# A change to a kernel

A Trainium2 kernel in raw Bass. Each change is traced through the code before it is run; then its result is given, and at the end why.

## The inputs

From the reference program:

~~~python
kernel_name = 'mk_seq_postln_d1_jaxref_r8_3d1109'
~~~

The reference program's inputs, by name, type and shape:

~~~text
L0_attn_x: float32 [4, 256, 256]
L0_attn_w_in: float32 [1280, 256]
L0_attn_w_out: float32 [256, 256]
L0_ffn_gate_w: float32 [64, 256]
L0_ffn_experts_w1: float32 [64, 176, 256]
L0_ffn_experts_w2: float32 [64, 256, 176]
L0_ffn_shared_gate_up: float32 [704, 256]
L0_ffn_shared_down: float32 [256, 352]
~~~

## The kernel

This version passes the check below. Parts that the changes do not touch are left out, as marked.

~~~python
from contextlib import ExitStack
import concourse.bass as bass
from concourse import mybir
P = 128
F32 = mybir.dt.float32
BF16 = mybir.dt.bfloat16
U32 = mybir.dt.uint32
I32 = mybir.dt.int32
ALU = mybir.AluOpType
ACT = mybir.ActivationFunctionType
AX_X = mybir.AxisListType.X
B, S, D = 4, 256, 256
T = B * S
TT = T // P
TB = S // P
DC = D // P
HEADS, HD, CHUNK = 16, 16, 64
E, I, K = 64, 176, 6
IH = I // 2
SI = 2 * I
SM = [128, 128, 96]
RMS_EPS, LN_EPS = 1.1920928955078125e-07, 1e-5
RMAX = T // P
NTILE = RMAX * E
MT = E
XW = D + E
U = 8
LAG = 6
MAGIC = 12582912.0
C_ID, C_TRI, C_ONE, C_IOTA, C_TOK = 0, 128, 256, 384, 448
C_HS, C_JM, C_TWO, C_EPS, C_RMS, C_PAD = 456, 488, 489, 490, 491, 492
C_HX = C_PAD + P
C_END = C_HX + 2 * P
QA, QK, QV, QQ, QG = 3, 1, 2, 0, 4
def build(nc, x_tok, x_t, w_in, w_out, gate, w1, w2, gu, down, const, out):
    x1_dram = nc.dram_tensor("x1_rows", [T + P, XW], F32).ap()
    table_dram = nc.dram_tensor("slot_tokens", [NTILE, P], F32).ap()
    sum_dram = [nc.dram_tensor(f"sum{i}", [T + P, D], F32).ap() for i in range(2)]
    with ExitStack() as ctx:
        def sb(name, shape, dt=F32):
            return ctx.enter_context(nc.sbuf_tensor(name, shape, dt))
        def sem(name):
            return ctx.enter_context(nc.semaphore(name))
        bank = [ctx.enter_context(nc.psum_tensor(f"bank{i}", [P, 512], F32)) for i in range(8)]
        cst = sb("cst", [P, C_END])
# ... lines 46 to 50 left out
        guw = sb("guw", [P, DC, 2 * SI])
        downw = sb("downw", [P, 3, D])
        tri = sb("tri", [P, P], BF16)
        ones = sb("ones", [P, P], BF16)
        half = sb("half", [P, S])
        zero = sb("zero", [P, NTILE])
        W = DC * S
        shared_mem = sb("shared_mem", [P, max(18 * W, U * (3 * D + I))])
        (av0, av1, kk0, kk1, vv0, vv1, qq0, qq1, gg0, gg1, sq, first, carry, pref, rp, wk, st, yT) = [
            shared_mem[:, i * W:(i + 1) * W] for i in range(18)]
        av, kk, vv, qq, gg = (av0, av1), (kk0, kk1), (vv0, vv1), (qq0, qq1), (gg0, gg1)
# ... lines 62 to 65 left out
        mv = sb("mv", [P, TB, 2])
        ve = sb("ve", [P, TB])
        rstd = sb("rstd", [P, TB])
        x1 = sb("x1", [P, TT, D])
        x1T = sb("x1T", [P, DC, T])
# ... lines 71 to 93 left out
        tidf = sb("tidf", [MT, 1])
# ... lines 95 to 97 left out
        over_slots = sb("over_slots", [MT, P])
        gidx = sb("gidx", [P, E], U32)
        over_gidx = sb("over_gidx", [P, MT], U32)
        gcur = sb("gcur", [P, U], U32)
        sg = [sb(f"sg{i}", [P, 512]) for i in range(2)]
        hsh = sb("hsh", [P, 3, T])
        w1r = sb("w1r", [P, U, DC * I])
# ... lines 105 to 110 left out
        loaded = [sem(f"loaded{i}") for i in range(9)]
        LX, LXT, LWIN, LWOUT, LGATE, LGU, LDN, LCST, LDN2 = range(9)
        proj_ready = sem("proj_ready")
        evac = sem("evac")
# ... lines 115 to 118 left out
        qscale_used = sem("qscale_used")
        y_ready = sem("y_ready")
        attn_ready = sem("attn_ready")
        attn_used = sem("attn_used")
        var_ready = sem("var_ready")
        rstd_ready = sem("rstd_ready")
        x1_ready = sem("x1_ready")
        x1_stored = sem("x1_stored")
        x1t_ready = sem("x1t_ready")
        x1t_copied = sem("x1t_copied")
# ... lines 129 to 133 left out
        scattered = sem("scattered")
        zero_ready = sem("zero_ready")
        table_zeroed = sem("table_zeroed")
        half_ready = sem("half_ready")
        tri_ready = sem("tri_ready")
        exp_ready = sem("exp_ready")
        sh_gu_ready = sem("sh_gu_ready")
        sh_silu_ready = sem("sh_silu_ready")
        sh_h_ready = sem("sh_h_ready")
        sh_y_ready = sem("sh_y_ready")
        sh_y_used = sem("sh_y_used")
        cnt_ready = sem("cnt_ready")
        tid_ready = sem("tid_ready")
        trow_ready = sem("trow_ready")
# ... lines 148 to 151 left out
        gcur_ready = sem("gcur_ready")
        pool_turn = sem("pool_turn")
# ... lines 154 to 160 left out
        added = [sem(f"added{u}") for u in range(U)]
# ... lines 162 to 185 left out
        y_copied = sem("y_copied")
# ... lines 187 to 191 left out
        def wait_from(eng, s, base, off):
            if isinstance(base, int) and base + off <= 0:
                return
            eng.wait_ge(s, base + off)
        block = ctx.enter_context(nc.Block())
        @block.sync
        def _(sp):
            sp.dma_start(xT[:], x_t.rearrange("(c p) t -> p c t", p=P)).then_inc(loaded[LXT], 16)
            sp.dma_start(win[:], w_in.rearrange("(c p) n -> p c n", p=P)).then_inc(loaded[LWIN], 16)
            sp.dma_start(cst[:], const).then_inc(loaded[LCST], 16)
            sp.dma_start(wout[:], w_out.rearrange("(c p) n -> p c n", p=P)).then_inc(loaded[LWOUT], 16)
            sp.dma_start(xtok[:], x_tok.rearrange("(t p) d -> p t d", p=P)).then_inc(loaded[LX], 16)
            sp.dma_start(gatew[:], gate.rearrange("(c p) n -> p c n", p=P)).then_inc(loaded[LGATE], 16)
            sp.wait_ge(loaded[LCST], 16)
            sp.dma_start(table_dram.rearrange("(n p) c -> p n c", p=P),
                         cst[:, None, C_PAD:C_PAD + P].broadcast_to([P, NTILE // P, P])).then_inc(table_zeroed, 16)
            sp.wait_ge(zero_ready, 1)
            sp.dma_start(x1_dram[T:T + P, :], zero[:, 0:XW]).then_inc(pads_stored, 16)
            sp.dma_start(sum_dram[0][T:T + P, :], zero[:, 0:D]).then_inc(pads_stored, 16)
            sp.dma_start(sum_dram[1].rearrange("(n p) d -> p n d", p=P),
                         zero[:, None, 0:D].broadcast_to([P, TT + 1, D])).then_inc(pads_stored, 16)
            sp.dma_start(guw[:], gu.rearrange("(c p) n -> p c n", p=P)).then_inc(loaded[LGU], 16)
            sp.dma_start(downw[:, 0:2, :], down[0:2 * P].rearrange("(c p) n -> p c n", p=P)).then_inc(loaded[LDN], 16)
            sp.dma_start(downw[0:SM[2], 2, :], down[2 * P:SI]).then_inc(loaded[LDN2], 16)
            def load_weights(u, expert):
                sp.dma_start(w1r[:, u, :], w1[bass.ds(expert * P, P), :]).then_inc(w_ready[u], 16)
                sp.dma_start(w2r[:, u, :], w2[bass.ds(expert * IH, IH), :]).then_inc(w_ready[u], 16)
            for j in range(U):
                load_weights(j, j)
            for b in range(B):
                sp.wait_ge(x1_ready, b + 1)
                sp.dma_start(x1_dram[b * S:(b + 1) * S, 0:D].rearrange("(t p) d -> p t d", p=P),
                             x1[:, b * TB:(b + 1) * TB, :]).then_inc(x1_stored, 16)
            sp.wait_ge(cw_ready, 1)
            sp.dma_start(x1_dram[0:T, D:XW].rearrange("(t p) e -> p t e", p=P), cw[:]).then_inc(cw_stored, 16)
            sp.wait_ge(scattered, 16 * TT * K)
            sp.dma_start(slots[:], table_dram[0:E, :]).then_inc(slots_loaded, 16)
            sp.wait_ge(sh_y_used, TT)
            sp.dma_start(sum_dram[0][0:T].rearrange("(t p) d -> p t d", p=P), x1[:]).then_inc(base_stored, 16)
            with sp.Fori(0, E // U - 1) as g:
                for u in range(U):
                    sp.wait_ge(ymm_ready, U * g + u + 1)
                    sp.wait_ge(w_ready[u], 32 * g + 32)
                    load_weights(u, U * g + U + u)
            over = sp.value_load(meta[0:1, MT:MT + 1], min_val=0, max_val=MT)
            with sp.If(over > 0):
                sp.wait_ge(ymm_ready, E)
                with sp.Fori(0, over) as n:
                    tile = sp.value_load(meta[0:1, bass.ds(n, 1)], min_val=E, max_val=NTILE - 1)
                    expert = sp.snap(tile % E)
                    sp.dma_start(w1r[:, 0, :], w1[bass.ds(expert * P, P), :]).then_inc(over_w, 16)
                    sp.dma_start(w2r[:, 0, :], w2[bass.ds(expert * IH, IH), :]).then_inc(over_w, 16)
                    sp.wait_ge(over_added, 16 * n + 16)
                    sp.sem_inc(sp_turn, 1)
            sp.wait_ge(routed_done, 1)
            for b in range(B):
                for dst, src in ((x1, sum_dram[0]), (xtok, sum_dram[1])):
                    sp.dma_start(dst[:, b * TB:(b + 1) * TB, :],
                                 src[b * S:(b + 1) * S].rearrange("(t p) d -> p t d", p=P)).then_inc(sum_loaded[b], 16)
            for t in range(TT):
                sp.wait_ge(fin_ready, t + 1)
                sp.dma_start(out[t * P:(t + 1) * P, :], x1[:, t, :]).then_inc(out_stored, 16)
            sp.wait_ge(out_stored, 16 * TT)
        @block.gpsimd
        def _(pool):
            nc.gpsimd.memset(zero[:], 0.0).then_inc(zero_ready, 1)
            nc.gpsimd.memset(half[:], -0.5).then_inc(half_ready, 1)
            pool.wait_ge(half_ready, 1)
            for t in range(B + 3):
                if 0 <= t - 1 < B:
                    pool.wait_ge(var_ready, t)
                    if t > 1:
                        pool.wait_ge(x1_ready, t - 1)
                    nc.gpsimd.tensor_tensor(rstd[:], ve[:], half[:, 0:TB], ALU.pow).then_inc(rstd_ready, 1)
                if 0 <= t - 3 < B:
                    b = t - 3
                    pool.wait_ge(slot_ready, b + 1)
                    if b == 0:
                        pool.wait_ge(table_zeroed, 16)
                        pool.wait_ge(loaded[LCST], 16)
                    for n in range(b * TB * K, (b + 1) * TB * K):
                        t_ = n // K
                        nc.gpsimd.indirect_dma_start(
                            table_dram.rearrange("a b -> (a b)").rearrange("(n o) -> n o", o=1),
                            bass.IndirectOffsetOnAxis(ap=slot[:, n:n + 1], axis=0),
                            cst[:, C_TOK + t_:C_TOK + t_ + 1], None).then_inc(scattered, 16)
            pool.wait_ge(gidx_ready, 1)
            pool.wait_ge(x1_stored, 16 * B)
            pool.wait_ge(cw_stored, 16)
            pool.wait_ge(pads_stored, 48)
            def gather(g, off):
                u = off % U
                if off >= U:
                    pool.wait_ge(added[u], 16 * (g + off // U))
                    pool.sem_inc(pool_turn, 1)
                nc.gpsimd.tensor_copy(gcur[:, u:u + 1], gidx[:, bass.ds(U * g + off, 1)]).then_inc(gcur_ready, 1)
                pool.wait_ge(gcur_ready, U * g + off + 1)
                pool.sem_inc(pool_turn, 1)
                nc.gpsimd.indirect_dma_start(xg[:, u, :], None, x1_dram,
                                             bass.IndirectOffsetOnAxis(ap=gcur[:, u:u + 1], axis=0)
                                             ).then_inc(xg_ready[u], 16)
            def add(g, off):
                u, before = off % U, off - 2
                if before >= 0:
                    pool.wait_ge(added[before % U], 16 * (g + before // U + 1))
                pool.wait_ge(y_copied, U * g + off + 1)
                pool.sem_inc(pool_turn, 1)
                nc.gpsimd.indirect_dma_start(sum_dram[u % 2], bass.IndirectOffsetOnAxis(ap=gcur[:, u:u + 1], axis=0),
                                             ysb[:, u, :], None, compute_op=ALU.add).then_inc(added[u], 16)
            for s in range(2 * U):
                gather(0, s)
                if s == LAG:
                    pool.wait_ge(base_stored, 16)
                if s >= LAG:
                    add(0, s - LAG)
            with pool.Fori(0, E // U - 2) as g:
                for s in range(2 * U, 3 * U):
                    gather(g, s)
                    add(g, s - LAG)
            for s in range(E, E + LAG):
                add(0, s - LAG)
            for u in range(U):
                pool.wait_ge(added[u], 16 * (E // U))
            pool.wait_ge(meta_ready, 2)
            over = pool.value_load(meta[0:1, MT:MT + 1], min_val=0, max_val=MT)
            with pool.If(over > 0):
                nc.gpsimd.indirect_dma_start(over_slots[:], None, table_dram,
                                             bass.IndirectOffsetOnAxis(ap=tidu[:, 0:1], axis=0)).then_inc(over_rows, 16)
                pool.wait_ge(over_gidx_ready, 1)
                with pool.Fori(0, over) as n:
                    nc.gpsimd.tensor_copy(gcur[:, 0:1], over_gidx[:, bass.ds(n, 1)]).then_inc(over_gcur, 1)
                    pool.wait_ge(over_gcur, n + 1)
                    pool.sem_inc(pool_turn, 1)
# ... lines 325 to 328 left out
                    nc.gpsimd.indirect_dma_start(sum_dram[0], bass.IndirectOffsetOnAxis(ap=gcur[:, 0:1], axis=0),
                                                 ysb[:, 0, :], None, compute_op=ALU.add).then_inc(over_added, 16)
                    pool.wait_ge(over_added, 16 * n + 16)
                    pool.sem_inc(pool_turn, 1)
            pool.sem_inc(routed_done, 1)
        @block.scalar
        def _(act):
            act.wait_ge(loaded[LCST], 16)
            for t in range(B + 2):
                if t < B:
                    i = t % 2
                    if t >= 2:
                        act.wait_ge(y_ready, t - 1)
                    act.wait_ge(proj_ready, 5 * t + 1)
                    nc.scalar.activation(av[i][:], bank[QA][:], ACT.Sigmoid, bias=cst[:, C_TWO:C_TWO + 1]).then_inc(evac, 1)
                    act.wait_ge(proj_ready, 5 * t + 2)
                    nc.scalar.activation(kk[i][:], bank[QK][:], ACT.Tanh).then_inc(evac, 1)
                    act.wait_ge(proj_ready, 5 * t + 3)
                    nc.scalar.activation(vv[i][:], bank[QV][:], ACT.Copy).then_inc(evac, 1)
                    act.wait_ge(proj_ready, 5 * t + 4)
                    if t > 0:
# ... lines 350 to 353 left out
                    nc.scalar.activation(gg[i][:], bank[QG][:], ACT.Sigmoid).then_inc(evac, 1)
                    act.wait_ge(sumsq_ready, t + 1)
                    if t > 0:
                        act.wait_ge(rsq_ready, t)
                    nc.scalar.activation(msq[:], bank[6][0:HEADS, 0:S], ACT.Sqrt,
                                         bias=cst[0:HEADS, C_RMS:C_RMS + 1]).then_inc(msq_ready, 1)
                if 0 <= t - 2 < B:
                    b = t - 2
                    act.wait_ge(x1t_ready, b + 1)
                    nc.scalar.activation(x1T[:, :, b * S:(b + 1) * S],
                                         bank[7][:].rearrange("p (c t) -> p c t", c=DC), ACT.Copy).then_inc(x1t_copied, 1)
            act.wait_ge(mask_ready, B)
            nc.scalar.activation(ex[:], lg[:], ACT.Exp).then_inc(exp_ready, 1)
            for n in range(6):
                m = SM[n // 2]
                act.wait_ge(sh_gu_ready, 2 * n + 1)
                if n >= 2:
                    act.wait_ge(sh_h_ready, n - 1)
                nc.scalar.activation(sg[n % 2][0:m, :], bank[n % 2][0:m, :], ACT.Silu).then_inc(sh_silu_ready, 1)
            def silu(g, off):
                u = off % U
                act.wait_ge(h_ready, U * g + off + 1)
                wait_from(act, ht_ready, U * g, off - (U - 1))
                nc.scalar.activation(hs[:, u, :], bank[2 + u % 2][:, 0:I], ACT.Silu).then_inc(silu_ready, 1)
            def weigh_y(g, off):
                u = off % U
                act.wait_ge(ymm_ready, U * g + off + 1)
                nc.scalar.activation(ysb[:, u, :], bank[6 + u % 2][:, 0:D], ACT.Copy,
                                     scale=xg[:, u, bass.ds(U * g + D + off, 1)]).then_inc(y_copied, 1)
            for s in range(2 * U):
                if s >= 1:
# ... lines 385 to 405 left out
            for t in range(TT):
                act.wait_ge(fvar_ready, t + 1)
                nc.scalar.activation(fstd[:, t:t + 1], fvar[:, t:t + 1], ACT.Sqrt,
                                     bias=cst[:, C_EPS:C_EPS + 1]).then_inc(fstd_ready, 1)
        @block.tensor
        def _(pe):
            mm, tp = nc.tensor.matmul, nc.tensor.transpose
            pe.wait_ge(loaded[LXT], 16)
            pe.wait_ge(loaded[LWIN], 16)
            for t in range(B + 3):
                if 0 <= t - 3 < B:
                    b = t - 3
                    pe.wait_ge(mask_ready, b + 1)
# ... lines 419 to 481 left out
                        last = mm(bank[6][:, c * S:(c + 1) * S], cst[0:HEADS, C_HX + c * P:C_HX + (c + 1) * P],
                                  rsq[:], start=True, stop=True)
                    last.then_inc(qscale_ready, 1)
            pe.wait_ge(rank_used, B)
            for k in range(TT):
                last = mm(bank[5][:, 0:E], ones[:], mask[:, k, :], start=(k == 0), stop=(k == TT - 1))
            last.then_inc(cnt_ready, 1)
            pe.wait_ge(loaded[LGU], 16)
            pe.wait_ge(evac, 6 * B)
            for n in range(6):
                m, half_ = SM[n // 2], n % 2
                if n >= 2:
                    pe.wait_ge(sh_h_ready, n - 1)
                for part, bk in ((0, n % 2), (1, 2 + n % 2)):
                    col = part * SI + (n // 2) * P
                    for c in range(DC):
                        last = mm(bank[bk][0:m, :], guw[:, c, col:col + m], x1T[:, c, half_ * 512:(half_ + 1) * 512],
                                  start=(c == 0), stop=(c == DC - 1))
                    last.then_inc(sh_gu_ready, 1)
                if n == 0:
                    pe.wait_ge(tid_ready, 2)
                    mm(bank[7][0:1, 0:MT], tidf[:, 0:1], cst[0:MT, C_ID:C_ID + MT],
                       start=True, stop=True).then_inc(trow_ready, 1)
            pe.wait_ge(loaded[LDN], 16)
            pe.wait_ge(loaded[LDN2], 16)
            pe.wait_ge(sh_h_ready, 6)
            pe.wait_ge(qscale_used, B)
            for t in range(TT):
                bk = 4 if t % 2 == 0 else 6
                if t >= 2:
                    pe.wait_ge(sh_y_used, t - 1)
                for n, m in enumerate(SM):
                    last = mm(bank[bk][:, 0:D], hsh[0:m, n, t * P:(t + 1) * P], downw[0:m, n, :],
                              start=(n == 0), stop=(n == 2))
                last.then_inc(sh_y_ready, 1)
            pe.wait_ge(slots_loaded, 16)
            pe.wait_ge(meta_ready, 2)
            tp(bank[7][:, 0:E], slots[:], cst[0:E, C_ID:C_ID + E]).then_inc(slots_turned, 1)
            pe.wait_ge(sh_y_used, TT)
            pe.wait_ge(gidx_ready, 1)
            def turn_x(g, off):
                u = off % U
                pe.wait_ge(xg_ready[u], 16 * (g + off // U + 1))
                wait_from(pe, xt_copied, U * g, off - 1)
                for c in range(DC):
                    last = tp(bank[u % 2][:, c * P:(c + 1) * P], xg[:, u, c * P:(c + 1) * P], ident)
                last.then_inc(xt_ready, 1)
            def up(g, off):
                u = off % U
                pe.wait_ge(w_ready[u], 32 * (g + off // U + 1))
                wait_from(pe, silu_ready, U * g, off - 1)
                pe.wait_ge(xt_copied, U * g + off + 1)
                for c in range(DC):
                    last = mm(bank[2 + u % 2][:, 0:I], xgT[:, u, c * P:(c + 1) * P],
                              w1r[:, u, c * I:(c + 1) * I], start=(c == 0), stop=(c == DC - 1))
                last.then_inc(h_ready, 1)
            def turn_h(g, off):
                u = off % U
                wait_from(pe, ht_copied, U * g, off - 1)
                pe.wait_ge(silu_ready, U * g + off + 1)
                for c in range(2):
                    last = tp(bank[4 + u % 2][0:IH, c * P:(c + 1) * P], hs[:, u, c * IH:(c + 1) * IH], ident)
                last.then_inc(ht_ready, 1)
            def down_(g, off):
                u = off % U
                wait_from(pe, y_copied, U * g, off - 1)
                pe.wait_ge(ht_copied, U * g + off + 1)
                for c in range(2):
                    last = mm(bank[6 + u % 2][:, 0:D], hT[0:IH, u, c * P:(c + 1) * P],
                              w2r[:, u, c * D:(c + 1) * D], start=(c == 0), stop=(c == 1))
                last.then_inc(ymm_ready, 1)
# ... lines 553 to 598 left out
        def _(dve):
            v = nc.vector
            steps = [0]
            def link(ins):
                steps[0] += 1
                ins.then_inc(dstep, 1)
                dve.wait_ge(dstep, steps[0])
# ... lines 606 to 608 left out
            link(v.memset(carry.rearrange(grid, c=DC, s=CHUNK)[:, :, 0, 0:1], 0.0))
            dve.wait_ge(loaded[LCST], 16)
            v.tensor_copy(tri[:], cst[:, C_TRI:C_TRI + P]).then_inc(tri_ready, 1)
            v.tensor_copy(ones[:], cst[:, C_ONE:C_ONE + P]).then_inc(tri_ready, 1)
            def recurrence(b):
                i = b % 2
                a, k_, v_, q_, g_ = av[i], kk[i], vv[i], qq[i], gg[i]
                starts = a[:].rearrange("p (n s) -> p n s", s=CHUNK)[:, :, 0]
                dve.wait_ge(evac, 6 * b + 1)
                link(v.tensor_scalar(a[:], a[:], 0.6, 0.9995, ALU.max, ALU.min))
                link(v.tensor_copy(first.rearrange("p (n s) -> p n s", s=CHUNK)[:, :, 0], starts))
                link(v.memset(starts, 0.0))
                link(v.tensor_tensor_scan(pref, a[:], first, 0.0, ALU.mult, ALU.add))
                link(v.tensor_scalar(rp, pref, 1e-6, None, ALU.max))
                link(v.reciprocal(rp, rp))
                dve.wait_ge(evac, 6 * b + 3)
                link(v.tensor_tensor(wk, k_[:], v_[:], ALU.mult))
                link(v.tensor_tensor(wk, wk, rp, ALU.mult))
                link(v.tensor_copy(carry.rearrange(grid, c=DC, s=CHUNK)[:, :, 1:, 0],
                                   pref.rearrange(grid, c=DC, s=CHUNK)[:, :, 0:S // CHUNK - 1, CHUNK - 1]))
                link(v.tensor_tensor_scan(st, carry, wk, 0.0, ALU.mult, ALU.add))
                dve.wait_ge(msq_ready, b + 1)
                if b > 0:
                    dve.wait_ge(qscale_ready, b)
                v.reciprocal(rsq[:], msq[:]).then_inc(rsq_ready, 1)
                link(v.tensor_tensor(st, pref, st, ALU.mult))
                dve.wait_ge(evac, 6 * b + 5)
                dve.wait_ge(qscale_ready, b + 1)
                v.tensor_tensor(wk, q_[:], bank[6][:], ALU.mult).then_inc(qscale_used, 1)
                dve.wait_ge(qscale_used, b + 1)
                link(v.tensor_tensor(wk, wk, st, ALU.mult))
                link(v.tensor_tensor(wk, wk, v_[:], ALU.subtract))
                dve.wait_ge(evac, 6 * b + 6)
                link(v.tensor_tensor(wk, wk, g_[:], ALU.mult))
                if b > 0:
                    dve.wait_ge(attn_ready, b)
                v.tensor_tensor(yT, wk, v_[:], ALU.add).then_inc(y_ready, 1)
            def norm(b):
                dve.wait_ge(attn_ready, b + 1)
                dve.wait_ge(loaded[LX], 16)
                link(v.tensor_tensor(res[:], bank[7][:].rearrange("p (t d) -> p t d", t=TB),
                                     xtok[:, b * TB:(b + 1) * TB, :], ALU.add))
                for i in range(TB):
                    link(v.bn_stats(bst[:, i, :], res[:, i, :]))
                for i in range(TB):
                    link(v.bn_aggr(mv[:, i, :], bst[:, i, :]))
                v.tensor_scalar(ve[:], mv[:, :, 1], LN_EPS, None, ALU.add).then_inc(var_ready, 1)
                dve.wait_ge(rstd_ready, b + 1)
                for i in range(TB):
                    ins = v.tensor_scalar(x1[:, b * TB + i, :], res[:, i, :], mv[:, i, 0:1], rstd[:, i:i + 1],
                                          ALU.subtract, ALU.mult)
                    if i < TB - 1:
                        link(ins)
                ins.then_inc(x1_ready, 1)
            def choose(b):
                dve.wait_ge(logit_ready, b + 1)
                t0, t1 = b * TB, (b + 1) * TB
                link(v.tensor_copy(lg[:, t0:t1, :], bank[5][:, 0:TB * E].rearrange("p (t e) -> p t e", t=TB)))
                for t in range(t0, t1):
                    link(v.max(top[:, t, :], lg[:, t, :]))
                for t in range(t0, t1):
                    link(v.max_index(topi[:, t, :], top[:, t, :], lg[:, t, :]))
                link(v.tensor_copy(topf[:, t0:t1, :], topi[:, t0:t1, :]))
                for i, t in enumerate(range(t0, t1)):
                    link(v.tensor_tensor(oneh[:, i * K:(i + 1) * K, :],
                                         cst[:, None, C_IOTA:C_IOTA + E].broadcast_to([P, K, E]),
                                         topf[:, t, 0:K, None].broadcast_to([P, K, E]), ALU.is_equal))
                for i, t in enumerate(range(t0, t1)):
                    link(v.tensor_scalar(lg[:, t, :], lg[:, t, :], top[:, t, 0:1], None, ALU.subtract))
                for t in range(t0, t1):
                    i = t - t0
                    with nc.allow_low_precision(reason="zeros and ones are exact in bfloat16"):
                        ins = v.tensor_reduce(mask[:, t, :], oneh[:, i * K:(i + 1) * K, :].rearrange("p k e -> p e k"),
                                              AX_X, ALU.add)
                    if t < t1 - 1:
                        link(ins)
                ins.then_inc(mask_ready, 1)
            def place(b):
                t0, t1 = b * TB, (b + 1) * TB
                dve.wait_ge(rank_ready, b + 1)
                for i in range(TB):
                    ins = v.tensor_tensor(prod[:, i * K:(i + 1) * K, :], oneh[:, i * K:(i + 1) * K, :],
                                          bank[5][:, None, 128 + i * E:128 + (i + 1) * E].broadcast_to([P, K, E]),
                                          ALU.mult)
                    if i < TB - 1:
                        link(ins)
                ins.then_inc(rank_used, 1)
                dve.wait_ge(rank_used, b + 1)
                link(v.tensor_reduce(rsel[:], prod[:], AX_X, ALU.add))
                link(v.tensor_scalar(rfl[:], rsel[:], 1.0 / P, -63.5 / P, ALU.mult, ALU.add))
                link(v.tensor_scalar(rfl[:], rfl[:], MAGIC, -MAGIC, ALU.add, ALU.add))
                link(v.scalar_tensor_tensor(sbase[:], rfl[:], float((E - 1) * P), rsel[:], ALU.mult, ALU.add))
                v.scalar_tensor_tensor(slot[:, t0 * K:t1 * K].rearrange("p (t k) -> p t k", k=K),
                                       topf[:, t0:t1, 0:K], float(P),
                                       sbase[:].rearrange("p (t k) -> p t k", k=K),
                                       ALU.mult, ALU.add).then_inc(slot_ready, 1)
            for t in range(B + 3):
                if 0 <= t - 3 < B:
                    place(t - 3)
                if t < B:
                    recurrence(t)
                if 0 <= t - 1 < B:
                    norm(t - 1)
                if 0 <= t - 2 < B:
                    choose(t - 2)
            dve.wait_ge(exp_ready, 1)
            dve.wait_ge(mask_ready, B)
            link(v.tensor_reduce(den[:], ex[:], AX_X, ALU.add))
            link(v.reciprocal(rden[:], den[:]))
# ... lines 718 to 720 left out
            link(v.reciprocal(rden[:], den[:]))
            v.tensor_tensor(cw[:], ex[:], rden[:, :, None].broadcast_to([P, TT, E]), ALU.mult).then_inc(cw_ready, 1)
            dve.wait_ge(cnt_ready, 1)
            link(v.tensor_copy(cnt[:], bank[5][:, 0:E]))
            for r in range(1, RMAX):
                link(v.tensor_scalar(over[:, r - 1, :], cnt[:], float(P * r), None, ALU.is_gt))
            NO = (RMAX - 1) * E
# ... lines 728 to 730 left out
            link(v.tensor_reduce(osum[:], olt[:], AX_X, ALU.add))
            v.tensor_scalar(tidf[:], osum[0:MT, :], float(E), float(NTILE - 1), ALU.add, ALU.min).then_inc(tid_ready, 1)
            dve.wait_ge(tid_ready, 1)
            v.tensor_copy(tidu[:], tidf[:]).then_inc(tid_ready, 1)
            v.tensor_copy(meta[0:1, MT:MT + 1], opre[0:1, NO - 1:NO]).then_inc(meta_ready, 1)
            dve.wait_ge(trow_ready, 1)
            v.tensor_copy(meta[0:1, 0:MT], bank[7][0:1, 0:MT]).then_inc(meta_ready, 1)
            for n in range(6):
                m, half_ = SM[n // 2], n % 2
                dve.wait_ge(sh_gu_ready, 2 * n + 2)
                dve.wait_ge(sh_silu_ready, n + 1)
                v.tensor_tensor(hsh[0:m, n // 2, half_ * 512:(half_ + 1) * 512], sg[n % 2][0:m, :],
                                bank[2 + n % 2][0:m, :], ALU.mult).then_inc(sh_h_ready, 1)
            for t in range(TT):
                bk = 4 if t % 2 == 0 else 6
                dve.wait_ge(sh_y_ready, t + 1)
                dve.wait_ge(x1_stored, 16 * B)
                v.tensor_tensor(x1[:, t, :], x1[:, t, :], bank[bk][:, 0:D], ALU.add).then_inc(sh_y_used, 1)
            dve.wait_ge(slots_turned, 1)
            v.tensor_copy(gidx[:], bank[7][:, 0:E]).then_inc(gidx_ready, 1)
            def keep_x(g, off):
                u = off % U
                wait_from(dve, h_ready, U * g, off - (U - 1))
                dve.wait_ge(xt_ready, U * g + off + 1)
                v.tensor_copy(xgT[:, u, :], bank[u % 2][:, 0:D]).then_inc(xt_copied, 1)
            def keep_h(g, off):
                u = off % U
                wait_from(dve, ymm_ready, U * g, off - (U - 1))
                dve.wait_ge(ht_ready, U * g + off + 1)
                v.tensor_copy(hT[0:IH, u, :], bank[4 + u % 2][0:IH, 0:2 * P]).then_inc(ht_copied, 1)
# ... lines 761 to 780 left out
            def finish(t):
                dve.wait_ge(fstd_ready, t + 1)
                link(v.reciprocal(fstd[:, t:t + 1], fstd[:, t:t + 1]))
                v.tensor_scalar(x1[:, t, :], x1[:, t, :], fmv[:, t, 0:1], fstd[:, t:t + 1],
                                ALU.subtract, ALU.mult).then_inc(fin_ready, 1)
# ... lines 786 to 814 left out
def kernel(**inputs):
# ... lines 816 to 835 left out
    aps = [nc.dram_tensor(k, a.shape, F32, kind="ExternalInput").ap() for k, a in arrays.items()]
    out = nc.dram_tensor("out", [T, D], F32, kind="ExternalOutput").ap()
# ... lines 838 to 841 left out
~~~

## The check

Each version is built for the chip and then run in the instruction-level simulator with its race detector on. The run must end, and the outputs must be finite and agree with the reference within bounds. A version can fail by a data race, a semaphore race, a deadlock, NaN or inf, wrong values, a read of memory that it has not written, or a refusal by the build. The simulator fills memory that was never written with NaN and refuses most reads of bytes that still belong to an earlier tile. The race detector takes semaphore waits and drains, with what follows from them, as order. Queue order serves between TensorE's matmuls and transposes, except in the row-tile case below; on another engine it does not order a compute instruction's write after an earlier compute instruction's read, whatever the distance. It also counts as data races, when nothing orders them, two engines on one PSUM bank and 32-partition quadrant, reads included; two matmuls from different row tiles of one tiling mode into one bank and quadrant; and two Pool instructions in which different Q7 cores both read or both write the same 16 partitions, the cores being counted from each operand's start partition. A wait on an engine's compute instruction covers its earlier compute instructions. Most reads of SBUF or PSUM bytes last written under another tensor's name are refused, padding included.

## Change 1, to the kernel above

~~~diff
--- before.py
+++ after.py
@@ -52,7 +52,6 @@
         downw = sb("downw", [P, 3, D])
         tri = sb("tri", [P, P], BF16)
         ones = sb("ones", [P, P], BF16)
-        half = sb("half", [P, S])
         zero = sb("zero", [P, NTILE])
         W = DC * S
         shared_mem = sb("shared_mem", [P, max(18 * W, U * (3 * D + I))])
@@ -98,7 +97,7 @@
         over_slots = sb("over_slots", [MT, P])
         gidx = sb("gidx", [P, E], U32)
         over_gidx = sb("over_gidx", [P, MT], U32)
-        gcur = sb("gcur", [P, U], U32)
+        gcur = sb("gcur", [P, 2 * U], U32)
         sg = [sb(f"sg{i}", [P, 512]) for i in range(2)]
         hsh = sb("hsh", [P, 3, T])
         w1r = sb("w1r", [P, U, DC * I])
@@ -134,7 +133,10 @@
         scattered = sem("scattered")
         zero_ready = sem("zero_ready")
         table_zeroed = sem("table_zeroed")
-        half_ready = sem("half_ready")
+        kv_ready = sem("kv_ready")
+        gated_q_ready = sem("gated_q_ready")
+        gated_v_ready = sem("gated_v_ready")
+        rest_ready = sem("rest_ready")
         tri_ready = sem("tri_ready")
         exp_ready = sem("exp_ready")
         sh_gu_ready = sem("sh_gu_ready")
@@ -255,14 +257,18 @@
         @block.gpsimd
         def _(pool):
             nc.gpsimd.memset(zero[:], 0.0).then_inc(zero_ready, 1)
-            nc.gpsimd.memset(half[:], -0.5).then_inc(half_ready, 1)
-            pool.wait_ge(half_ready, 1)
             for t in range(B + 3):
-                if 0 <= t - 1 < B:
-                    pool.wait_ge(var_ready, t)
-                    if t > 1:
-                        pool.wait_ge(x1_ready, t - 1)
-                    nc.gpsimd.tensor_tensor(rstd[:], ve[:], half[:, 0:TB], ALU.pow).then_inc(rstd_ready, 1)
+                if t < B:
+                    i = t % 2
+                    pool.wait_ge(evac, 6 * t + 3)
+                    nc.gpsimd.tensor_tensor(kk[i], kk[i], vv[i], ALU.mult).then_inc(kv_ready, 1)
+                    pool.wait_ge(evac, 6 * t + 6)
+                    nc.gpsimd.tensor_tensor(qq[i], qq[i], gg[i], ALU.mult).then_inc(gated_q_ready, 1)
+                    pool.wait_ge(gated_q_ready, t + 1)
+                    nc.gpsimd.tensor_tensor(gg[i], gg[i], vv[i], ALU.mult).then_inc(gated_v_ready, 1)
+                    pool.wait_ge(kv_ready, t + 1)
+                    pool.wait_ge(gated_v_ready, t + 1)
+                    nc.gpsimd.tensor_tensor(vv[i], vv[i], gg[i], ALU.subtract).then_inc(rest_ready, 1)
                 if 0 <= t - 3 < B:
                     b = t - 3
                     pool.wait_ge(slot_ready, b + 1)
@@ -279,24 +285,32 @@
             pool.wait_ge(x1_stored, 16 * B)
             pool.wait_ge(cw_stored, 16)
             pool.wait_ge(pads_stored, 48)
+            def number(g, off):
+                if off >= 2 * U:
+                    for i in range(4):
+                        pool.wait_ge(added[(off + i) % U], 16 * (2 * g + off // U - 1))
+                    pool.sem_inc(pool_turn, 1)
+                c = off % (2 * U)
+                nc.gpsimd.tensor_copy(gcur[:, c:c + 4], gidx[:, bass.ds(2 * U * g + off, 4)]).then_inc(gcur_ready, 1)
+                pool.wait_ge(gcur_ready, 2 * U // 4 * g + off // 4 + 1)
+                pool.sem_inc(pool_turn, 1)
             def gather(g, off):
-                u = off % U
+                if off % 4 == 0:
+                    number(g, off)
+                u, c = off % U, off % (2 * U)
                 if off >= U:
-                    pool.wait_ge(added[u], 16 * (g + off // U))
+                    pool.wait_ge(y_copied, 2 * U * g + off - U + 1)
                     pool.sem_inc(pool_turn, 1)
-                nc.gpsimd.tensor_copy(gcur[:, u:u + 1], gidx[:, bass.ds(U * g + off, 1)]).then_inc(gcur_ready, 1)
-                pool.wait_ge(gcur_ready, U * g + off + 1)
-                pool.sem_inc(pool_turn, 1)
                 nc.gpsimd.indirect_dma_start(xg[:, u, :], None, x1_dram,
-                                             bass.IndirectOffsetOnAxis(ap=gcur[:, u:u + 1], axis=0)
+                                             bass.IndirectOffsetOnAxis(ap=gcur[:, c:c + 1], axis=0)
                                              ).then_inc(xg_ready[u], 16)
             def add(g, off):
-                u, before = off % U, off - 2
+                u, c, before = off % U, off % (2 * U), off - 2
                 if before >= 0:
-                    pool.wait_ge(added[before % U], 16 * (g + before // U + 1))
-                pool.wait_ge(y_copied, U * g + off + 1)
+                    pool.wait_ge(added[before % U], 16 * (2 * g + before // U + 1))
+                pool.wait_ge(y_copied, 2 * U * g + off + 1)
                 pool.sem_inc(pool_turn, 1)
-                nc.gpsimd.indirect_dma_start(sum_dram[u % 2], bass.IndirectOffsetOnAxis(ap=gcur[:, u:u + 1], axis=0),
+                nc.gpsimd.indirect_dma_start(sum_dram[u % 2], bass.IndirectOffsetOnAxis(ap=gcur[:, c:c + 1], axis=0),
                                              ysb[:, u, :], None, compute_op=ALU.add).then_inc(added[u], 16)
             for s in range(2 * U):
                 gather(0, s)
@@ -304,12 +318,12 @@
                     pool.wait_ge(base_stored, 16)
                 if s >= LAG:
                     add(0, s - LAG)
-            with pool.Fori(0, E // U - 2) as g:
-                for s in range(2 * U, 3 * U):
+            with pool.Fori(0, E // (2 * U) - 1) as g:
+                for s in range(2 * U, 4 * U):
                     gather(g, s)
                     add(g, s - LAG)
             for s in range(E, E + LAG):
-                add(0, s - LAG)
+                add(E // (2 * U) - 1, s - LAG - (E - 2 * U))
             for u in range(U):
                 pool.wait_ge(added[u], 16 * (E // U))
             pool.wait_ge(meta_ready, 2)
@@ -334,6 +348,13 @@
         @block.scalar
         def _(act):
             act.wait_ge(loaded[LCST], 16)
+            def shared_gate(half):
+                for n in range(3 * half, 3 * half + 3):
+                    m = SM[n % 3]
+                    act.wait_ge(sh_gu_ready, 2 * n + 1)
+                    if n >= 2:
+                        act.wait_ge(sh_h_ready, n - 1)
+                    nc.scalar.activation(sg[n % 2][0:m, :], bank[n % 2][0:m, :], ACT.Silu).then_inc(sh_silu_ready, 1)
             for t in range(B + 2):
                 if t < B:
                     i = t % 2
@@ -362,14 +383,16 @@
                     act.wait_ge(x1t_ready, b + 1)
                     nc.scalar.activation(x1T[:, :, b * S:(b + 1) * S],
                                          bank[7][:].rearrange("p (c t) -> p c t", c=DC), ACT.Copy).then_inc(x1t_copied, 1)
+                if 0 <= t - 1 < B:
+                    act.wait_ge(var_ready, t)
+                    if t > 1:
+                        act.wait_ge(x1_ready, t - 1)
+                    nc.scalar.activation(rstd[:], ve[:], ACT.Sqrt, bias=cst[:, C_EPS:C_EPS + 1]).then_inc(rstd_ready, 1)
+                if t == B:
+                    shared_gate(0)
             act.wait_ge(mask_ready, B)
             nc.scalar.activation(ex[:], lg[:], ACT.Exp).then_inc(exp_ready, 1)
-            for n in range(6):
-                m = SM[n // 2]
-                act.wait_ge(sh_gu_ready, 2 * n + 1)
-                if n >= 2:
-                    act.wait_ge(sh_h_ready, n - 1)
-                nc.scalar.activation(sg[n % 2][0:m, :], bank[n % 2][0:m, :], ACT.Silu).then_inc(sh_silu_ready, 1)
+            shared_gate(1)
             def silu(g, off):
                 u = off % U
                 act.wait_ge(h_ready, U * g + off + 1)
@@ -377,6 +400,8 @@
                 nc.scalar.activation(hs[:, u, :], bank[2 + u % 2][:, 0:I], ACT.Silu).then_inc(silu_ready, 1)
             def weigh_y(g, off):
                 u = off % U
+                if off >= U:
+                    act.wait_ge(added[u], 16 * (g + off // U))
                 act.wait_ge(ymm_ready, U * g + off + 1)
                 nc.scalar.activation(ysb[:, u, :], bank[6 + u % 2][:, 0:D], ACT.Copy,
                                      scale=xg[:, u, bass.ds(U * g + D + off, 1)]).then_inc(y_copied, 1)
@@ -412,6 +437,34 @@
             mm, tp = nc.tensor.matmul, nc.tensor.transpose
             pe.wait_ge(loaded[LXT], 16)
             pe.wait_ge(loaded[LWIN], 16)
+            def shared_up(half):
+                pe.wait_ge(loaded[LGU], 16)
+                pe.wait_ge(evac, 6 * B)
+                pe.wait_ge(x1t_copied, B // 2 * (half + 1))
+                for n in range(3 * half, 3 * half + 3):
+                    m = SM[n % 3]
+                    if n >= 2:
+                        pe.wait_ge(sh_h_ready, n - 1)
+                    for part, bk in ((0, n % 2), (1, 2 + n % 2)):
+                        col = part * SI + (n % 3) * P
+                        for c in range(DC):
+                            last = mm(bank[bk][0:m, :], guw[:, c, col:col + m],
+                                      x1T[:, c, half * (T // 2):(half + 1) * (T // 2)],
+                                      start=(c == 0), stop=(c == DC - 1))
+                        last.then_inc(sh_gu_ready, 1)
+            def shared_down(half):
+                pe.wait_ge(loaded[LDN], 16)
+                pe.wait_ge(loaded[LDN2], 16)
+                pe.wait_ge(sh_h_ready, 3 * (half + 1))
+                pe.wait_ge(qscale_used, B)
+                for t in range(TT // 2 * half, TT // 2 * (half + 1)):
+                    bk = 4 if t % 2 == 0 else 6
+                    if t >= 2:
+                        pe.wait_ge(sh_y_used, t - 1)
+                    for n, m in enumerate(SM):
+                        last = mm(bank[bk][:, 0:D], hsh[0:m, n, t * P:(t + 1) * P], downw[0:m, n, :],
+                                  start=(n == 0), stop=(n == 2))
+                    last.then_inc(sh_y_ready, 1)
             for t in range(B + 3):
                 if 0 <= t - 3 < B:
                     b = t - 3
@@ -482,41 +535,22 @@
                         last = mm(bank[6][:, c * S:(c + 1) * S], cst[0:HEADS, C_HX + c * P:C_HX + (c + 1) * P],
                                   rsq[:], start=True, stop=True)
                     last.then_inc(qscale_ready, 1)
+                if t == B:
+                    shared_up(0)
+                if t == B + 1:
+                    shared_down(0)
             pe.wait_ge(rank_used, B)
             for k in range(TT):
                 last = mm(bank[5][:, 0:E], ones[:], mask[:, k, :], start=(k == 0), stop=(k == TT - 1))
             last.then_inc(cnt_ready, 1)
-            pe.wait_ge(loaded[LGU], 16)
-            pe.wait_ge(evac, 6 * B)
-            for n in range(6):
-                m, half_ = SM[n // 2], n % 2
-                if n >= 2:
-                    pe.wait_ge(sh_h_ready, n - 1)
-                for part, bk in ((0, n % 2), (1, 2 + n % 2)):
-                    col = part * SI + (n // 2) * P
-                    for c in range(DC):
-                        last = mm(bank[bk][0:m, :], guw[:, c, col:col + m], x1T[:, c, half_ * 512:(half_ + 1) * 512],
-                                  start=(c == 0), stop=(c == DC - 1))
-                    last.then_inc(sh_gu_ready, 1)
-                if n == 0:
-                    pe.wait_ge(tid_ready, 2)
-                    mm(bank[7][0:1, 0:MT], tidf[:, 0:1], cst[0:MT, C_ID:C_ID + MT],
-                       start=True, stop=True).then_inc(trow_ready, 1)
-            pe.wait_ge(loaded[LDN], 16)
-            pe.wait_ge(loaded[LDN2], 16)
-            pe.wait_ge(sh_h_ready, 6)
-            pe.wait_ge(qscale_used, B)
-            for t in range(TT):
-                bk = 4 if t % 2 == 0 else 6
-                if t >= 2:
-                    pe.wait_ge(sh_y_used, t - 1)
-                for n, m in enumerate(SM):
-                    last = mm(bank[bk][:, 0:D], hsh[0:m, n, t * P:(t + 1) * P], downw[0:m, n, :],
-                              start=(n == 0), stop=(n == 2))
-                last.then_inc(sh_y_ready, 1)
+            shared_up(1)
+            pe.wait_ge(tid_ready, 2)
+            mm(bank[7][0:1, 0:MT], tidf[:, 0:1], cst[0:MT, C_ID:C_ID + MT],
+               start=True, stop=True).then_inc(trow_ready, 1)
             pe.wait_ge(slots_loaded, 16)
             pe.wait_ge(meta_ready, 2)
             tp(bank[7][:, 0:E], slots[:], cst[0:E, C_ID:C_ID + E]).then_inc(slots_turned, 1)
+            shared_down(1)
             pe.wait_ge(sh_y_used, TT)
             pe.wait_ge(gidx_ready, 1)
             def turn_x(g, off):
@@ -612,7 +646,7 @@
             v.tensor_copy(ones[:], cst[:, C_ONE:C_ONE + P]).then_inc(tri_ready, 1)
             def recurrence(b):
                 i = b % 2
-                a, k_, v_, q_, g_ = av[i], kk[i], vv[i], qq[i], gg[i]
+                a, kv, rest, gated_q = av[i], kk[i], vv[i], qq[i]
                 starts = a[:].rearrange("p (n s) -> p n s", s=CHUNK)[:, :, 0]
                 dve.wait_ge(evac, 6 * b + 1)
                 link(v.tensor_scalar(a[:], a[:], 0.6, 0.9995, ALU.max, ALU.min))
@@ -621,9 +655,8 @@
                 link(v.tensor_tensor_scan(pref, a[:], first, 0.0, ALU.mult, ALU.add))
                 link(v.tensor_scalar(rp, pref, 1e-6, None, ALU.max))
                 link(v.reciprocal(rp, rp))
-                dve.wait_ge(evac, 6 * b + 3)
-                link(v.tensor_tensor(wk, k_[:], v_[:], ALU.mult))
-                link(v.tensor_tensor(wk, wk, rp, ALU.mult))
+                dve.wait_ge(kv_ready, b + 1)
+                link(v.tensor_tensor(wk, kv, rp, ALU.mult))
                 link(v.tensor_copy(carry.rearrange(grid, c=DC, s=CHUNK)[:, :, 1:, 0],
                                    pref.rearrange(grid, c=DC, s=CHUNK)[:, :, 0:S // CHUNK - 1, CHUNK - 1]))
                 link(v.tensor_tensor_scan(st, carry, wk, 0.0, ALU.mult, ALU.add))
@@ -632,17 +665,15 @@
                     dve.wait_ge(qscale_ready, b)
                 v.reciprocal(rsq[:], msq[:]).then_inc(rsq_ready, 1)
                 link(v.tensor_tensor(st, pref, st, ALU.mult))
-                dve.wait_ge(evac, 6 * b + 5)
+                dve.wait_ge(gated_q_ready, b + 1)
                 dve.wait_ge(qscale_ready, b + 1)
-                v.tensor_tensor(wk, q_[:], bank[6][:], ALU.mult).then_inc(qscale_used, 1)
+                v.tensor_tensor(wk, gated_q, bank[6][:], ALU.mult).then_inc(qscale_used, 1)
                 dve.wait_ge(qscale_used, b + 1)
                 link(v.tensor_tensor(wk, wk, st, ALU.mult))
-                link(v.tensor_tensor(wk, wk, v_[:], ALU.subtract))
-                dve.wait_ge(evac, 6 * b + 6)
-                link(v.tensor_tensor(wk, wk, g_[:], ALU.mult))
+                dve.wait_ge(rest_ready, b + 1)
                 if b > 0:
                     dve.wait_ge(attn_ready, b)
-                v.tensor_tensor(yT, wk, v_[:], ALU.add).then_inc(y_ready, 1)
+                v.tensor_tensor(yT, wk, rest, ALU.add).then_inc(y_ready, 1)
             def norm(b):
                 dve.wait_ge(attn_ready, b + 1)
                 dve.wait_ge(loaded[LX], 16)
@@ -652,8 +683,9 @@
                     link(v.bn_stats(bst[:, i, :], res[:, i, :]))
                 for i in range(TB):
                     link(v.bn_aggr(mv[:, i, :], bst[:, i, :]))
-                v.tensor_scalar(ve[:], mv[:, :, 1], LN_EPS, None, ALU.add).then_inc(var_ready, 1)
+                v.tensor_copy(ve[:], mv[:, :, 1]).then_inc(var_ready, 1)
                 dve.wait_ge(rstd_ready, b + 1)
+                link(v.reciprocal(rstd[:], rstd[:]))
                 for i in range(TB):
                     ins = v.tensor_scalar(x1[:, b * TB + i, :], res[:, i, :], mv[:, i, 0:1], rstd[:, i:i + 1],
                                           ALU.subtract, ALU.mult)
@@ -702,6 +734,19 @@
                                        topf[:, t0:t1, 0:K], float(P),
                                        sbase[:].rearrange("p (t k) -> p t k", k=K),
                                        ALU.mult, ALU.add).then_inc(slot_ready, 1)
+            def shared_h(half):
+                for n in range(3 * half, 3 * half + 3):
+                    m = SM[n % 3]
+                    dve.wait_ge(sh_gu_ready, 2 * n + 2)
+                    dve.wait_ge(sh_silu_ready, n + 1)
+                    v.tensor_tensor(hsh[0:m, n % 3, half * (T // 2):(half + 1) * (T // 2)], sg[n % 2][0:m, :],
+                                    bank[2 + n % 2][0:m, :], ALU.mult).then_inc(sh_h_ready, 1)
+            def add_shared(half):
+                dve.wait_ge(x1_stored, 16 * B)
+                for t in range(TT // 2 * half, TT // 2 * (half + 1)):
+                    dve.wait_ge(sh_y_ready, t + 1)
+                    v.tensor_tensor(x1[:, t, :], x1[:, t, :], bank[4 if t % 2 == 0 else 6][:, 0:D],
+                                    ALU.add).then_inc(sh_y_used, 1)
             for t in range(B + 3):
                 if 0 <= t - 3 < B:
                     place(t - 3)
@@ -711,6 +756,10 @@
                     norm(t - 1)
                 if 0 <= t - 2 < B:
                     choose(t - 2)
+                if t == B:
+                    shared_h(0)
+                if t == B + 1:
+                    add_shared(0)
             dve.wait_ge(exp_ready, 1)
             dve.wait_ge(mask_ready, B)
             link(v.tensor_reduce(den[:], ex[:], AX_X, ALU.add))
@@ -733,21 +782,12 @@
             dve.wait_ge(tid_ready, 1)
             v.tensor_copy(tidu[:], tidf[:]).then_inc(tid_ready, 1)
             v.tensor_copy(meta[0:1, MT:MT + 1], opre[0:1, NO - 1:NO]).then_inc(meta_ready, 1)
+            shared_h(1)
             dve.wait_ge(trow_ready, 1)
             v.tensor_copy(meta[0:1, 0:MT], bank[7][0:1, 0:MT]).then_inc(meta_ready, 1)
-            for n in range(6):
-                m, half_ = SM[n // 2], n % 2
-                dve.wait_ge(sh_gu_ready, 2 * n + 2)
-                dve.wait_ge(sh_silu_ready, n + 1)
-                v.tensor_tensor(hsh[0:m, n // 2, half_ * 512:(half_ + 1) * 512], sg[n % 2][0:m, :],
-                                bank[2 + n % 2][0:m, :], ALU.mult).then_inc(sh_h_ready, 1)
-            for t in range(TT):
-                bk = 4 if t % 2 == 0 else 6
-                dve.wait_ge(sh_y_ready, t + 1)
-                dve.wait_ge(x1_stored, 16 * B)
-                v.tensor_tensor(x1[:, t, :], x1[:, t, :], bank[bk][:, 0:D], ALU.add).then_inc(sh_y_used, 1)
             dve.wait_ge(slots_turned, 1)
             v.tensor_copy(gidx[:], bank[7][:, 0:E]).then_inc(gidx_ready, 1)
+            add_shared(1)
             def keep_x(g, off):
                 u = off % U
                 wait_from(dve, h_ready, U * g, off - (U - 1))
~~~

### Trace

1. The hunks, in order.
 - SBUF `half` goes. `gcur` grows from `[P, 8]` to `[P, 16]` U32.
 - `half_ready` goes; `kv_ready`, `gated_q_ready`, `gated_v_ready` and `rest_ready` come.
 - Pool: the pow on `rstd` is replaced by four in-place products or differences on `kk`, `vv`, `qq`, `gg`.
 - Pool: `number` fills four `gcur` columns, `gather` waits on `y_copied`, `add` uses column `c`, and the loop strides 2U.
 - ACT: `shared_gate(half)`, a Sqrt into `rstd`, and a wait on `added` in `weigh_y`.
 - PE: `shared_up`/`shared_down` in halves on banks 0-3 and 4/6; the trow matmul on bank 7 moves.
 - DVE: shorter `recurrence`, reciprocal of `rstd`, `shared_h`/`add_shared` in halves, `gidx` copy before `add_shared(1)`.

2. Space: `half` frees 1 KiB and `gcur` takes 32 bytes per partition more. Usage shrinks. Whether a left-out line names `half` cannot be seen.

3. Algebra of the recurrence. Old: `(q*s*st - v)*g + v`. New: `gated_q = q*g`, `rest = v - g*v`, result `gated_q*s*st + rest`. These are the same value. `kv*rp` equals the old product too.

4. Pool ordering at t=0, i=0. `wait_ge(evac, 3)` gives k and v; `wait_ge(evac, 6)` gives q and g. Does the write to `gg` follow the read by the `qq` product? Yes: `pool.wait_ge(gated_q_ready, t + 1)`. The write to `vv` follows its two reads through the `kv_ready` and `gated_v_ready` waits, and the second makes `gg` visible. All operands are SBUF and start at partition 0, so each Q7 core stays on its own partitions.

5. Reuse two blocks later. ACT at t=2 overwrites `kk[0]`, `vv[0]`, `qq[0]`, `gg[0]` after `act.wait_ge(y_ready, 1)`. That increment is on the `yT` instruction, issued after `dve.wait_ge(rest_ready, 1)`. The rest increment covers all four Pool operations, and DVE's own reads come earlier. At t=3 the wait is 2, for i=1. Lines 350-353 (ACT, q and its square) are left out; with the `evac` wait at 6t+6 all of that block's evacuations are finished before `qq` changes.

6. Could Pool block DVE? At t=3 Pool does block 3's products first, then waits `slot_ready` 1. DVE runs `place(0)` before `recurrence(3)`, and ACT's evacuations need only `y_ready` 2. No cycle there.

7. `wk` hazards. The first write of `wk` in block b follows the `yT` read of block b-1; several `link` waits lie between and cover it. The `bank[6]` product is followed by `wait_ge(qscale_used, b + 1)`, then a linked multiply by `st`, then the final add.

8. The `rstd` move. ACT at t=1 waits `var_ready` 1 and writes `rstd`; DVE waits `rstd_ready` 1, links the reciprocal, and uses it. At t=2 ACT waits `x1_ready` 1, so the old reads are done. `ve` is rewritten only after `rstd_ready` of the block before. Epsilon now comes once, from `C_EPS` in the bias; its value is set in left-out lines, but the final norm uses the same column. Sqrt and reciprocal give 1/sqrt(var+eps).

9. Does ACT's new wait close a cycle? At t=2 ACT does its projections, `msq`, the x1T copy, then waits `var_ready` 2. DVE reaches that in `norm(1)` after `recurrence(2)`, which needs, among others, `msq_ready` 3 (ACT's, already given), and `qscale_ready` 3 and `attn_ready` 2, both PE work of iteration 2. No projection is printed ahead of the PE loop, so nothing printed makes PE need ACT's iteration 3. Lines 419-481 of PE are left out, and the order inside an iteration is not judged.

10. Iteration t=B=4. PE reaches `shared_up(0)` and waits `evac` 24 and `x1t_copied` 2; ACT has both by t=3. n=0 and n=1 fill banks 0/2 and 1/3; n=2 waits `sh_h_ready` 1. ACT at t=4 copies x1T(2), writes `rstd` for block 3, then runs `shared_gate(0)`. DVE at t=4 runs `place(1)`, `norm(3)`, `choose(2)`, then `shared_h(0)`. Each need is produced before the partner's shared part, so n=0 completes and n=2 goes on. Bank 0 is rewritten only after DVE's n=0, which itself waited for ACT's Silu.

11. Second half numbers. n=3 has m=`SM[0]`=128, bank 1, and waits `sh_h_ready` 2; n=5 has m=96 and waits 4. `sg[1]` is rewritten at n=3 after `sh_h_ready` 2. `hsh[0:m, n % 3, 512:1024]` matches columns `(n % 3) * P` of `guw`, and tiles t=4..7 read it after `sh_h_ready` 6. Moving operands are 512 wide, one bank each.

12. `shared_down(0)` at t=5 waits `sh_h_ready` 3, which DVE finishes in t=4. Banks 4 and 6 are free by `evac` 24 and `qscale_used` 4. t=2 waits `sh_y_used` 1, t=3 waits 2; in the second half t=4 waits 3. DVE's `add_shared(0)` waits `x1_stored` 64, and SP issues those stores after `x1_ready` only. PE's reads of `x1` for blocks 0 and 1 precede `sh_y_ready` 1, so the in-place add is ordered after them.

13. Tail. PE: cnt, `shared_up(1)`, trow, slot transpose, `shared_down(1)`. DVE: tid, `shared_h(1)`, meta from bank 7, gidx, `add_shared(1)`. Trow needs `tid_ready` 2, set before `shared_h(1)`; bank 7 was freed by `x1t_copied` 4. The transpose waits `meta_ready` 2, after the read of trow. SP loads slots before its `sh_y_used` 8 wait. The order is acyclic.

14. Pool loop numbers. Fori runs g=0..2, off 16..31, tiles 16..63. `gcur_ready`: off=16, g=0 waits 5 after four prologue copies; off=28 waits 8; g=1, off=16 waits 9. The last slice is columns 60..63 of `gidx`, inside 64.

15. Is a `gcur` column replaced while in use? At tile 16, columns 0..3 are replaced after `added[0..3]` reach 16, so adds 0..3 are complete, and their gathers before them. At off=24 the threshold is 32, tiles 8..11 in columns 8..11, with adds up to 17 already issued. At g=1, off=24 it is 64, tiles 24..27. The wait on 16 at off=16 may find tile 8's add in flight on `added[0]`; could its increments stand in for tile 0's? `add(0, 2)` already waited for `added[0]` 16 before tile 8 was issued, so 16 can only be tile 0's.

16. `xg` and `ysb`. Gather 8 waits `y_copied` 1: ACT has read the scale, and PE's transpose precedes it in the chain. `ysb[:, 0, :]` is rewritten for tile 8 after `act.wait_ge(added[0], 16)`. Add 0 is issued at s=6, after `base_stored` and `y_copied` 1, so ACT's wait is met. At s=16 Pool needs adds 0..3 only. ACT's steady loop is partly left out (385-405); with an offset of at least U the wait holds.

17. Add chains: g=1, before=8 waits 16*4, the fourth add on slot 0, tile 24. The epilogue calls `add(3, 10..15)`, tiles 58..63, columns 10..15, `y_copied` 59..64, first `added[0]` 128. Same-parity adds stay serial. The closing waits of 128 hold.

18. Weighing. No fault is found in the printed lines. The riskiest new access is ACT's overwrite of `ysb` against the accumulating DMA, closed by `act.wait_ge(added[u], 16 * (g + off // U))`; next is Pool's in-place `vv`, closed by the `kv_ready` and `gated_v_ready` waits. Residual risk is in the hidden PE order and in rounding near expert choices. The forecast is a pass.

Verdict before the run: it passes the check (chance of passing: 82 in 100).

### Result

The version passed the check.

## Why change 1 passed

A near version deadlocked:

~~~text
DeadlockException: Deadlock detected!
simulate(): machine quiescent with 26 timeline(s) still parked — deadlock:
  Core 0: PE waits for DVE, DVE waits for PE.
  The program has branches, so an instruction said to be still to come may never run.
  Core 0: PE is stuck at I-1757 (Matmult, kernel.py:451): sh_h_ready (Sem141) is 3 and must be >= 4. DVE I-2713 (TensorTensor, kernel.py:742) would add 1, but comes 2 instructions after I-2710, where DVE is stuck; 2 more instructions would add to it.
[cut]
~~~

From that version to this one:

~~~diff
--- before.py
+++ after.py
@@ -783,7 +783,7 @@
             v.tensor_copy(tidu[:], tidf[:]).then_inc(tid_ready, 1)
             v.tensor_copy(meta[0:1, MT:MT + 1], opre[0:1, NO - 1:NO]).then_inc(meta_ready, 1)
+            shared_h(1)
             dve.wait_ge(trow_ready, 1)
             v.tensor_copy(meta[0:1, 0:MT], bank[7][0:1, 0:MT]).then_inc(meta_ready, 1)
-            shared_h(1)
             dve.wait_ge(slots_turned, 1)
             v.tensor_copy(gidx[:], bank[7][:, 0:E]).then_inc(gidx_ready, 1)
~~~

The shared expert's second half is the easiest place to break. In `shared_up(1)` PE issues n=3, 4, 5, which wait on `sh_h_ready` 2, 3 and 4. The first half leaves the count at 3, so n=3 and n=4 pass, but n=5 needs the product DVE makes for n=3. PE issues the `trow_ready` matmul only after `shared_up(1)`.

DVE must therefore start `shared_h(1)` before `dve.wait_ge(trow_ready, 1)`, and this version does. Its inputs do not depend on trow: `sh_gu_ready` comes from PE, `sh_silu_ready` from ACT, and `tid_ready` 2, which trow needs, is set beforehand. After the n=3 product PE can finish n=5 and issue trow; DVE copies `meta` after its three products.

The near version had `shared_h(1)` after that wait. Its message shows the ring: PE stuck with `sh_h_ready` "is 3 and must be >= 4", and the DVE TensorTensor that would add 1 still two instructions beyond where DVE is stuck. That DVE's stuck instruction is held by `trow_ready` is read from the code; the message does not name that semaphore. The rule is in the code and the message: each engine runs its stream in order, so a wait placed ahead of the work its signaller needs closes a cycle.

The trace in hindsight. Step 13 decided it, with the counts of step 11: it lists `shared_h(1)` before the meta copy from bank 7 and calls the order acyclic, but never says that n=5's wait on 4 needs DVE's n=3 product before `trow_ready`.

Step 6 is false in "ACT's evacuations need only `y_ready` 2": the code also has `act.wait_ge(proj_ready, 5 * t + 1)` and the later `proj_ready` waits. Step 12 is false in "after `x1_ready` only": SP passes `loaded[LCST]` and `zero_ready` first. Step 16 is false in "At s=16 Pool needs adds 0..3 only": in that iteration `gather` also waits for `y_copied` 9, and `add(0, 10)` waits for `added[0]` 32, which is tile 8's add, and for `y_copied` 11. None of these changes the result.

Steps 5, 9, 12 (PE's reads of `x1`) and 16 rested on left-out lines. The pass settles them, and the rounding doubt, for this checked run; it says nothing about the chip.

To carry over. When a block of paired work is split or moved across a handshake between two engines, check with real semaphore counts that neither engine waits for the handshake before issuing what the other needs to reach it.
